# A change to a kernel

A Trainium2 kernel in raw Bass. Each change is traced through the code before it is run; then its result is given, and at the end why.

## The inputs

From the reference program:

~~~python
kernel_name = 'mk_perceiver_d2_seqx_r4_04de15'
~~~

The reference program's inputs, by name, type and shape:

~~~text
x: float32 [1, 256, 512]
ctx_2048: float32 [1, 4096, 512]
L0_xattn_ln_w: float32 [512]
L0_xattn_ln_b: float32 [512]
L0_xattn_wq: float32 [2048, 512]
L0_xattn_wq_scale: float32 []
L0_xattn_q_in_scale: float32 [512]
L0_xattn_wqx: float32 [2048, 512]
L0_xattn_wqx_scale: float32 []
L0_xattn_qx_in_scale: float32 [512]
L0_xattn_wk: float32 [1024, 512]
L0_xattn_wk_scale: float32 []
L0_xattn_k_in_scale: float32 [512]
L0_xattn_wv: float32 [1024, 512]
L0_xattn_wv_scale: float32 []
L0_xattn_v_in_scale: float32 [512]
L0_xattn_w_kv_x: float32 [2048, 512]
L0_xattn_qln_w: float32 [128]
L0_xattn_qln_b: float32 [128]
L0_xattn_kln_w: float32 [128]
L0_xattn_kln_b: float32 [128]
L0_xattn_qxln_w: float32 [128]
L0_xattn_qxln_b: float32 [128]
L0_xattn_kxln_w: float32 [128]
L0_xattn_kxln_b: float32 [128]
L0_xattn_wproj: float32 [512, 4096]
L0_xattn_proj_w_scale: float32 []
L0_xattn_proj_in_scale: float32 []
L0_xattn_proj_smooth: float32 [4096]
L0_attn_W_Q: float32 [16, 128, 512]
L0_attn_W_K: float32 [16, 128, 512]
L0_attn_W_V: float32 [16, 128, 512]
L0_attn_W_O: float32 [16, 512, 128]
L0_ffn_gate_w: float32 [2048, 512]
L0_ffn_up_w: float32 [2048, 512]
L0_ffn_down_w: float32 [512, 2048]
L1_xattn_Wq: float32 [512, 512]
L1_xattn_bq: float32 [512]
L1_xattn_Wkv: float32 [512, 1024]
L1_xattn_bkv: float32 [1024]
L1_xattn_Wp: float32 [512, 512]
L1_xattn_bp: float32 [512]
L1_attn_wq: float32 [2048, 512]
L1_attn_wk: float32 [512, 512]
L1_attn_wv: float32 [512, 512]
L1_attn_wo: float32 [512, 2048]
L1_ffn_gate_w: float32 [32, 512]
L1_ffn_w_gate_up: float32 [32, 512, 704]
L1_ffn_w_down: float32 [32, 352, 512]
L1_ffn_ws_gate_up: float32 [512, 1408]
L1_ffn_ws_down: float32 [704, 512]
~~~

## The kernel

This version passes the check below. Parts that the changes do not touch are left out, as marked.

~~~python
from contextlib import ExitStack
import concourse.bass as bass
import numpy as np
from concourse import mybir
F32 = mybir.dt.float32
BF16 = mybir.dt.bfloat16
U8 = mybir.dt.uint8
U16 = mybir.dt.uint16
U32 = mybir.dt.uint32
ALU = mybir.AluOpType
ACT = mybir.ActivationFunctionType
AX = mybir.AxisListType
P = 128
TOK = 256
NT = TOK // P
DM = 512
KC = DM // P
D = 128
SC = 4096
NCT = SC // P
NH = 16
NG = 8
EPS = 1e-5
# ... lines 24 to 27 left out
DECAY_HEADS_PER_GROUP = 4
# ... lines 29 to 35 left out
EG = 8
# ... lines 37 to 40 left out
class Stage:
# ... lines 42 to 44 left out
        self.memory = ExitStack()
        return self
    def sb(self, name, shape, dt=F32):
        return self.memory.enter_context(self.nc.sbuf_tensor(f"{self.name}_{name}", shape, dt))
    def ps(self, name, shape, dt=F32):
        return self.memory.enter_context(self.nc.psum_tensor(f"{self.name}_{name}", shape, dt))
    def sem(self, name):
        s = self.nc.alloc_semaphore(f"{self.name}_{name}")
        self.sems.append(s)
        return s
# ... lines 55 to 58 left out
class Chain:
    def __init__(self, eng, sem, base=0):
        self.eng, self.sem, self.base, self.n = eng, sem, base, 0
    def after(self, ins):
        self.n += 1
        ins.then_inc(self.sem, 1)
        self.eng.wait_ge(self.sem, self.base + self.n)
    def settle(self, ins):
        self.after(ins)
        self.n += 1
        self.eng.sem_inc(self.sem, 1)
def fp8_round(dve, link, y, power, shifted, out):
    link(dve.tensor_scalar(power.bitcast(U16), y.bitcast(U16), 0x7F80, None, ALU.bitwise_and))
# ... lines 72 to 125 stand in the diff
        q = [st.sb(f"q{e}", [P, 2, TOK]) for e in range(2)]
        k = [st.sb(f"k{e}", [P, TOK]) for e in range(2)]
        val = [st.sb(f"val{e}", [P, NT, D]) for e in range(2)]
        prob = [st.sb(f"prob{n}", [P, NT, TOK]) for n in range(4)]
        probT = [st.sb(f"probT{n}", [P, NT, TOK]) for n in range(4)]
        peak = st.sb("peak", [P, 4, NT])
# ... lines 132 to 135 left out
        scores = [st.ps(f"scores{n}", [P, NT, TOK]) for n in range(4)]
        tp = [st.ps(f"tp{u}", [P, NT, TOK]) for u in range(2)]
        out = [st.ps(f"out{e}", [P, 2, TOK]) for e in range(2)]
        names = "free staged scores shift exp norm turned probT out put dve"
        s_free, s_in, s_sc, s_sh, s_exp, s_norm, s_tp, s_pt, s_out, s_put, s_dve = (st.sem(n) for n in names.split())
        with nc.Block() as block:
            @block.gpsimd
            def _(pool):
                with pool.Fori(0, NG // 2) as i:
                    for e in range(2):
                        pool.wait_ge(s_out, i * 4 + (2 * e + 2))
                        pool.sem_inc(s_free, 1)
                        pool.wait_ge(s_free, i * 2 + (e + 1))
                        pool.tensor_copy(q[e][:, :, :], qT[:, bass.ds(i * 4 + 2 * e, 2), :]).then_inc(s_in, 1)
                        pool.tensor_copy(k[e][:, :], kT[:, bass.ds(i * 2 + e, 1), :].rearrange("p a n -> p (a n)")).then_inc(s_in, 1)
                        pool.tensor_copy(val[e][:, :, :], v[:, :, bass.ds(i * (2 * D) + e * D, D)]).then_inc(s_in, 1)
            @block.tensor
            def _(pe):
                pe.sem_inc(s_out, 4)
                pe.sem_inc(s_tp, 4)
                with pe.Fori(0, NG // 2) as i:
                    def weigh(n):
                        e, u = n // 2, n % 2
                        pe.wait_ge(s_pt, i * 4 + (n + 5))
                        if u == 0:
                            pe.wait_ge(s_put, i * 2 + (e + 1))
                        for kt in range(NT):
                            mm = pe.matmul(out[e][:, u, :], val[e][:, kt, :], probT[n][:, kt, :], start=(kt == 0), stop=(kt == 1))
                        mm.then_inc(s_out, 1)
# ... lines 165 to 225 left out
def wide_cross_attention_stage(nc, C, ctxT, s_ctx, w, s_w, wkv_dram, q_dram, vecs, inv_smooth, cat, units, early):
# ... lines 227 to 230 left out
    VR, SR = LAG + 1, LAG - 1
# ... lines 232 to 234 left out
    with Stage(nc, "wide") as st:
# ... lines 236 to 238 left out
        values = [st.sb(f"values{i}", [P, 4, D]) for i in range(VR)]
# ... lines 240 to 246 left out
        eps = st.sb("eps", [P, 1])
        stats = st.sb("stats", [P, 4, 6])
        mv = st.sb("mv", [P, 4, 2])
        std = st.sb("std", [P, 4])
        rstd = st.sb("rstd", [P, 4])
# ... lines 252 to 256 left out
        b = st.ps("turned", [P, 4, P])
# ... lines 258 to 266 left out
        with nc.Block() as block:
# ... lines 268 to 294 left out
            def _(pool):
# ... lines 296 to 298 left out
                for m in range(N):
# ... lines 300 to 305 left out
                    for j in range(lowest, 4):
# ... lines 307 to 309 left out
                        ins = pool.tensor_tensor(sums[0][:, :], before, part[:, j, :], ALU.add)
# ... lines 311 to 361 left out
                def turn(n):
                    pe.wait_ge(s_kn, n + 1)
                    if n >= 1:
                        pe.wait_ge(s_kt, n)
                    for j in range(4):
                        mm = pe.transpose(b[:, j, :], keys[n % 2][:, j, :], C["ident"][:, :])
                    mm.then_inc(s_t, 1)
# ... lines 369 to 427 left out
                def keep_values(m, h):
                    act.wait_ge(s_vp, 2 * (m - LATE) + h + 1)
                    if h == 0:
                        act.wait_ge(s_o, m - VR + 1)
                    act.copy(values[m % VR][:, 2 * h:2 * h + 2, :], a[h][:, :, D:]).then_inc(s_vk, 1)
# ... lines 433 to 572 left out
        lhs = st.sb("lhs", [P, 2 * NH, TOK], F32R)
        raw = [st.sb(f"raw{i}", [P, CH, DM]) for i in range(NRAW)]
        hi = [st.sb(f"hi{i}", [P, CH, DM], F32R) for i in range(NSPLIT)]
        lo = [st.sb(f"lo{i}", [P, CH, DM], F32R) for i in range(NSPLIT)]
        acc = [st.ps(f"acc{t}", [P, DM]) for t in range(NT)]
        s_raw = [st.sem(f"raw_loaded{i}") for i in range(NRAW)]
        s_q, s_mm, s_hi, s_lo, s_dve = (st.sem(n) for n in ("rounded", "products", "high", "low", "dve"))
        with nc.Block() as block:
            @block.sync
            def _(sp):
                for c in range(NCH):
                    if c >= NRAW:
                        sp.wait_ge(s_lo, c - NRAW + 1)
                    sp.dma_start(raw[c % NRAW][:, :, :], w_dram[c]).then_inc(s_raw[c % NRAW], 16)
            @block.scalar
            def _(act):
                for c in range(NCH // 2, NCH):
                    act.copy(lhs[:, CH * c:CH * (c + 1), :], cat[:, CH * c:CH * (c + 1), :]).then_inc(s_q, 1)
                for c in range(NCH):
                    act.wait_ge(s_raw[c % NRAW], 16 * (c // NRAW + 1))
                    if c >= NSPLIT:
                        act.wait_ge(s_mm, c - NSPLIT + 1)
                    act.copy(hi[c % NSPLIT][:, :, :], raw[c % NRAW][:, :, :]).then_inc(s_hi, 1)
# ... lines 596 to 645 left out
    wqkv, wo, deq, raw, s_w, s_wo, s_unit = loads
# ... lines 647 to 662 left out
        sc = [st.ps(f"scores{u}", [P, 3, P]) for u in range(2)]
        tp = st.ps("turned", [P, 4, P])
        op = st.ps("out", [P, 2, TOK])
        acc = [st.ps(f"acc{t}", [P, DM]) for t in range(NT)]
        names = "masks proj proj_copied scores masked shift exp inv norm turned kept probT out z acc dequantised dve"
        (s_mk, s_p, s_pc, s_sc, s_ms, s_sh, s_exp, s_inv, s_norm, s_tp, s_kept, s_pt, s_out, s_z, s_acc, s_deq, s_dve) = (
            st.sem(n) for n in names.split())
# ... lines 670 to 698 left out
            def _(pool):
                pool.memset(mask[:, :, :], 0.0).then_inc(s_mk, 1)
                pool.wait_ge(s_mk, 1)
                for b in (0, 2):
                    pool.affine_select(out=mask[:, b, :], in_=mask[:, b, :], compare_op=ALU.is_ge, fill=-1e9, base=0,
                                       pattern=[[-1, P]], channel_multiplier=1).then_inc(s_mk, 1)
# ... lines 705 to 896 left out
        xT = st.sb("xT", [P, KC, TOK])
# ... lines 898 to 905 left out
        tp = [st.ps(f"tp{e}", [P, DM]) for e in range(2)]
        acc = [st.ps(f"acc{t}", [P, DM]) for t in range(NT)]
        names = "dequantised turned copied gate_up exp used down dve"
        s_q, s_t, s_c, s_g, s_e, s_u, s_dn, s_dve = (st.sem(n) for n in names.split())
# ... lines 910 to 935 left out
                def keep(n):
                    act.wait_ge(s_t, n + 3)
                    act.copy(hT[:, n, :, :].rearrange("p a b -> p (a b)"), tp[n % 2][:, :]).then_inc(s_c, 1)
# ... lines 939 to 948 left out
                def turn(n):
                    pe.wait_ge(s_q, n + 1)
                    if n >= 2:
                        pe.wait_ge(s_c, n - 1)
                    for j in range(4):
                        mm = pe.transpose(tp[n % 2][:, j * P:(j + 1) * P], deq[n % 2][:, j * P:(j + 1) * P], C["ident"][:, :])
                    mm.then_inc(s_t, 1)
# ... lines 956 to 988 left out
            def sb(name, shape):
                return inner.enter_context(nc.sbuf_tensor(name, shape, F32))
# ... lines 991 to 998 left out
                def _(sp):
                    sp.dma_start(wqkv[0][:, :, :, :], A["wqkv0"][0]).then_inc(s_w[0], 16)
                    sp.dma_start(deq[0][:, :], early[0]).then_inc(s_unit[0], 16)
                    sp.dma_start(raw[0][:, :], A["ffn_units"][1]).then_inc(s_unit[1], 16)
                    sp.dma_start(deq[2][:, :], early[1]).then_inc(s_unit[2], 16)
                    sp.dma_start(wo[0][:, :, :], A["wo0"][0]).then_inc(s_wo[0], 16)
                    sp.dma_start(wqkv[1][:, :, :, :], A["wqkv0"][1]).then_inc(s_w[1], 16)
                    sp.dma_start(wo[1][:, :, :], A["wo0"][1]).then_inc(s_wo[1], 16)
            layernorm_stage(nc, "ln1", C, x, xT)
            causal_attention_stage(nc, C, xT, A, x, weights, early, (wqkv, wo, deq, raw, s_w, s_wo, s_unit))
        xn = memory.enter_context(nc.sbuf_tensor("xn2", [P, NT, DM], F32))
        xT = memory.enter_context(nc.sbuf_tensor("xT2", [P, KC, TOK], F32))
# ... lines 1011 to 1032 left out
        tp = [st.ps(f"tp{i}", [P, 4, TOK], BF16) for i in range(4)]
        s_mm, s_q, s_t, s_dve = (st.sem(n) for n in ("products", "rounded", "turned", "dve"))
# ... lines 1035 to 1086 left out
        values = st.sb("values", [P, NCT, P], BF16)
# ... lines 1088 to 1126 left out
        tiles = [(s[0], s[1], s[2] // 4) for s in order if s[0] == "key product" and s[2] % 4 == 0 or s[0] == "value product" and s[1] >= 1 and s[2] % 4 == 0
                 or s[0] == "finish"]
# ... lines 1129 to 1163 left out
                pool.tensor_copy(fold[:, :], C["ident"][:, 0:HD]).then_inc(s_fold, 1)
                for k in range(1, P // HD):
                    pool.wait_ge(s_fold, k)
                    pool.tensor_tensor(fold[:, :], fold[:, :], C["ident"][:, k * HD:(k + 1) * HD], ALU.add).then_inc(s_fold, 1)
# ... lines 1168 to 1315 left out
                def keep_values(c, j):
                    if j == 0:
                        act.wait_ge(s_wv, 32 * (c + 1))
                    if c >= 1:
                        act.wait_ge(s_vq, 4 * (c - 1) + j // 2 + 1)
                    act.wait_ge(s_vm, c * NS + j + 1)
                    src = a[j % 4] if c == 0 else vp
                    act.activation(vT[:, j * 512:(j + 1) * 512], src[:, :], ACT.Identity, bias=vbias[:, 0:1]).then_inc(s_vc, 1)
# ... lines 1324 to 1469 left out
def projection_stage(nc, name, zT, n_in, w_dram, bias_dram, x):
    with Stage(nc, name) as st:
        w = st.sb("w", [P, n_in, DM])
        bias = st.sb("bias", [P, DM])
        acc = [st.ps(f"acc{t}", [P, DM]) for t in range(NT)]
        s_in, s_mm, s_dve = (st.sem(n) for n in ("loaded", "products", "dve"))
        with nc.Block() as block:
            @block.sync
            def _(sp):
                sp.dma_start(w[:, :, :], w_dram).then_inc(s_in, 16)
                sp.dma_start(bias[:, :], bias_dram).then_inc(s_in, 16)
            @block.tensor
            def _(pe):
                pe.wait_ge(s_in, 32)
                for t in range(NT):
                    for j in range(n_in):
                        mm = pe.matmul(acc[t][:, :], zT[:, j, t * P:(t + 1) * P], w[:, j, :], start=(j == 0), stop=(j == n_in - 1))
                    mm.then_inc(s_mm, 1)
            @block.vector
            def _(dve):
                link = Chain(dve, s_dve).after
                dve.wait_ge(s_in, 32)
                for t in range(NT):
                    link(dve.tensor_tensor(x[:, t, :], x[:, t, :], bias[:, :], ALU.add))
                    dve.wait_ge(s_mm, t + 1)
                    link(dve.tensor_tensor(x[:, t, :], x[:, t, :], acc[t][:, :], ALU.add))
def build_int8_attention(nc, C, A, x):
    with ExitStack() as memory:
        def sb(name, shape, dt=F32):
            return memory.enter_context(nc.sbuf_tensor(name, shape, dt))
# ... lines 1500 to 1505 left out
        s_ctx = nc.alloc_semaphore("ctx_loaded_again")
        s_wq = nc.alloc_semaphore("query_weights_loaded")
        s_wk = nc.alloc_semaphore("key_weights_loaded")
        s_wv = nc.alloc_semaphore("value_weights_loaded")
        queries = ExitStack()
        xT, wq, bq = (queries.enter_context(nc.sbuf_tensor(n, shape, F32)) for n, shape in (
            ("xT3", [P, KC, TOK]), ("x_wq", [P, KC, DM]), ("x_bq", [P, DM])))
        with Stage(nc, "ctx2") as st:
            s_z = st.sem("zero")
            with nc.Block() as block:
                @block.sync
                def _(sp):
                    sp.dma_start(wq[:, :, :], A["x_wq"]).then_inc(s_wq, 16)
# ... lines 1519 to 1524 left out
                        sp.dma_start(ctxT[:, kc, :], A["ctxT"][:, kc, :]).then_inc(s_ctx, 16)
                @block.vector
                def _(dve):
                    dve.memset(qrows[:, :, :], 0.0).then_inc(s_z, 1)
        with queries:
            layernorm_stage(nc, "ln3", C, x, xT)
# ... lines 1531 to 1716 stand in the diff
    link(dve.reciprocal(e, e))
    link(dve.tensor_tensor(e, e, gate, ALU.mult))
    return dve.tensor_tensor(out, e, up, ALU.mult)
def experts_stage(nc, C, A, x, out):
    NW = 5
    NB = NE // BATCH
    TILES = [(e, f0, m) for e in range(2) for f0, m in F_TILES]
    W = P + 2 * NE
    with Stage(nc, "moe") as st:
        gw = st.sb("gw", [P, KC, NE])
        earlier = st.sb("earlier", [P, 2, P])
        before = st.sb("before", [P, NE, NE])
        limits = st.sb("limits", [P, EG + NE])
        stats = st.sb("stats", [P, NT, 6])
        mv = st.sb("mv", [P, NT, 2])
        veps = st.sb("veps", [P, NT])
        std = st.sb("std", [P, NT])
        rstd = st.sb("rstd", [P, NT])
        xn = st.sb("xn", [P, NT, DM])
        xhi = st.sb("xn_high", [P, NT, DM], F32R)
        xlo = st.sb("xn_low", [P, NT, DM], F32R)
        xT = st.sb("xT", [P, KC, TOK])
# ... lines 1739 to 1743 left out
        keep = st.sb("keep", [P, NT, EG])
# ... lines 1745 to 1754 left out
        both = [st.sb(f"both{n}", [P, 2, TOK]) for n in range(6)]
# ... lines 1756 to 1765 left out
        acc = [st.ps(f"acc{t}", [P, DM]) for t in range(NT)]
        bank = [st.ps(f"bank{i}", [P, DM]) for i in range(4)]
        py = st.ps("py", [P, DM])
# ... lines 1769 to 1772 left out
        turned = [b[:, :].rearrange("p (k n) -> p k n", k=2) for b in (py, misc)]
# ... lines 1774 to 1777 left out
        s_w = [st.sem(f"gate_up_loaded{i}") for i in range(NW)]
# ... lines 1779 to 1787 left out
        with nc.Block() as block:
# ... lines 1789 to 1823 left out
            def _(pool):
                pool.iota(places[:, :], [[1, CAP]], channel_multiplier=0, allow_small_or_imprecise_dtypes=True).then_inc(s_c, 1)
                for t in range(NT):
                    pool.tensor_copy(table[:, t, 0:P], C["ident"][:, :]).then_inc(s_c, 1)
                pool.wait_ge(s_xhi, 1)
                pool.tensor_tensor(xlo[:, :, :], xn[:, :, :], xhi[:, :, :].bitcast(F32), ALU.subtract).then_inc(s_xlo, 1)
# ... lines 1830 to 1985 left out
            def _(dve):
# ... lines 1987 to 2030 left out
                def pick(q):
                    for t in range(NT):
                        ins = dve.tensor_tensor(picks[:, q, t, :, :], places[:, :].unsqueeze(1).to_broadcast([P, BATCH, CAP]),
# ... lines 2034 to 2042 left out
                for t in range(NT):
                    pairs = table[:, t, P:].rearrange("p (e z) -> p e z", z=2)
                    link(dve.tensor_copy(pairs[:, :, 0], prob[:, t, :]))
                    ins = dve.tensor_tensor(pairs[:, :, 1], prob[:, t, :], pairs[:, :, 0].bitcast(F32), ALU.subtract)
# ... lines 2047 to 2056 left out
                def keep_places(e):
# ... lines 2058 to 2060 left out
                    dve.tensor_reduce(coef[e % 2][:, :], placed[:, :, P + 2 * e:P + 2 * e + 2], AX.XY, ALU.add).then_inc(s_coef, 1)
                    dve.tensor_copy(puts[e % 2][:, :, :], placed[:, :, 0:P]).then_inc(s_puts, 1)
                def low(e):
                    dve.wait_ge(s_yh, e + 1)
                    dve.scalar_tensor_tensor(out=ylo[e % 2][:, :], in0=py[0:CAP, :], scalar=coef[e % 2][:, 0:1],
                                             in1=yhi[e % 2][:, :].bitcast(F32), op0=ALU.mult, op1=ALU.subtract).then_inc(s_yl, 1)
# ... lines 2067 to 2070 left out
                    keep_places(e)
                    if e + 1 < NE:
                        hidden(e + 1)
                    low(e)
                dve.wait_ge(s_ret, NE)
                for t in range(NT):
# ... lines 2077 to 2085 stand in the diff
    x = {k: np.asarray(v) for k, v in inputs.items()}
    def columns(v):
        return v.reshape(-1, P).T
    def turned(w, cols):
        return w.reshape(-1, cols, w.shape[1] // P, P).transpose(0, 3, 2, 1)
    def everywhere(v):
        return np.broadcast_to(v.reshape(1, -1), (P, v.size))
    A["x"] = x["x"].reshape(NT, P, DM).transpose(1, 0, 2)
    A["ctxT"] = x["ctx_2048"].reshape(SC, KC, P).transpose(2, 1, 0)
    n = "L0_xattn_"
    A["ln2"] = np.stack([columns(x[n + "ln_w"]), columns(x[n + "ln_b"])], 1)
# ... lines 2097 to 2102 left out
        A[k] = turned(x[n + k], 512)
# ... lines 2104 to 2122 left out
    A["d_wo"] = x["L1_attn_wo"].reshape(DM, 4, 4, D).transpose(1, 3, 2, 0)
    A["m_gate"] = x["L1_ffn_gate_w"].reshape(NE, KC, P).transpose(2, 1, 0)
    ws = x["L1_ffn_ws_gate_up"].reshape(DM, 2, 2, EI).transpose(2, 0, 1, 3).reshape(2, DM, 2 * EI)
    A["m_gu"] = np.concatenate([x["L1_ffn_w_gate_up"], ws], 0).reshape(NEA, KC, P, 2 * EI).transpose(0, 2, 1, 3)
    down = np.concatenate([x["L1_ffn_w_down"], x["L1_ffn_ws_down"].reshape(2, EI, DM)], 0)
    A["m_down_a"] = down[:, 0:2 * P].reshape(NEA, 2, P, DM).transpose(0, 2, 1, 3)
    A["m_down_b"] = down[:, 2 * P:]
    A.update(constants())
    return {k: np.ascontiguousarray(v) for k, v in A.items()}
def constants():
    C = {}
# ... lines 2134 to 2150 stand in the diff
    C["before"] = np.broadcast_to((e[None, :] < e[:, None]).astype(np.float32), (P, NE, NE))
    order = [np.arange(n) for n in (EG, NE)]
    limits = [k - 0.5 - (n - 1 - i) for k, n, i in zip((TOPG, TOPK), (EG, NE), order)]
    C["limits"] = np.broadcast_to(np.concatenate(limits).astype(np.float32), (P, EG + NE))
    return C
def front_stage(nc, C, A, x, W, scales_of, qT, q_dram, kT, v):
    ln2, in_scales, scales, wscale, vecs, smooth, inv_smooth = scales_of
    HC = 4
    NRAW, NSPLIT, NMM = 3, 4, 4
    with Stage(nc, "front") as st:
        qxT = st.sb("qxT", [P, NH, TOK])
# ... lines 2162 to 2168 left out
        raw = [st.sb(f"raw{i}", [P, KC, HC * D]) for i in range(NRAW)]
        ring = [st.sb(f"split{i}", [P, 2, KC, HC * D], F32R) for i in range(NSPLIT)]
        scaled = [st.sb(f"scaled{i}", [P, HC * D]) for i in range(2)]
        xn = st.sb("xn", [P, NT, DM])
# ... lines 2173 to 2184 left out
        stats = [st.sb(f"stats{i}", [P, HC, 6]) for i in range(2)]
        mv = [st.sb(f"mv{i}", [P, HC, 2]) for i in range(2)]
        std = [st.sb(f"std{i}", [P, HC]) for i in range(2)]
        rstd = [st.sb(f"rstd{i}", [P, HC]) for i in range(2)]
        norm = [st.sb(f"norm{i}", [P, HC, D]) for i in range(2)]
        mmp = [st.ps(f"mmp{i}", [P, HC, D]) for i in range(NMM)]
        tp = [st.ps(f"tp{i}", [P, HC, D]) for i in range(4)]
        s_x, s_scale, s_vec = st.sem("x_loaded"), st.sem("in_scales_loaded"), st.sem("vectors_loaded")
        s_raw = [st.sem(f"raw_loaded{i}") for i in range(NRAW)]
# ... lines 2194 to 2197 left out
        def split(b):
            return ring[b % NSPLIT][:, 0, :, :], ring[b % NSPLIT][:, 1, :, :]
        def step_tile(s):
            return mmp[s % NMM], tp[s % 4]
        with nc.Block() as block:
# ... lines 2203 to 2227 left out
            def _(pool):
# ... lines 2229 to 2241 left out
                def low(n):
# ... lines 2243 to 2246 left out
                    ins = pool.tensor_tensor(lo[:, kc, :], scaled[n % 2][:, :], hi[:, kc, :].bitcast(F32), ALU.subtract)
# ... lines 2248 to 2277 left out
                def turn(s):
                    pe.wait_ge(s_norm, s + 1)
                    if s >= 4:
                        pe.wait_ge(s_put, s - 3)
                    for h in range(HC):
                        mm = pe.transpose(tp[s % 4][:, h, :], norm[s % 2][:, h, :], C["ident"][:, :])
                    mm.then_inc(s_tp, 1)
# ... lines 2285 to 2315 left out
                def put(s):
                    _, _, ln, dst, i = blocks[s // 2]
                    act.wait_ge(s_tp, s + 1)
                    act.activation(dst[:, 4 * i:4 * i + 4, s % 2 * P:(s % 2 + 1) * P], tp[s % 4][:, :, :], ACT.Identity,
                                   bias=vecs[:, ln[1]:ln[1] + 1], scale=vecs[:, ln[0]:ln[0] + 1]).then_inc(s_put, 1)
# ... lines 2321 to 2430 left out
    tiles = [t for n in range(3) for t in (("key", n), ("value", n))] + [("key", n) for n in range(3, ns)] + [("value", n) for n in range(3, ns)]
# ... lines 2432 to 2509 left out
        def sb(name, shape, dt=F32):
            return memory.enter_context(nc.sbuf_tensor(name, shape, dt))
        x = sb("x_res", [P, NT, DM])
        ident = sb("ident", [P, P])
        ident16 = sb("ident16", [P, P], BF16)
        C = {"ident": ident, "ident16": ident16}
# ... lines 2516 to 2519 left out
                def _(sp):
                    sp.dma_start(x[:, :, :], A["x"]).then_inc(s_in, 16)
                    sp.wait_ge(s_in, 16)
                @block.gpsimd
                def _(pool):
                    pool.memset(ident[:, :], 0.0).then_inc(s_c, 1)
                    pool.wait_ge(s_c, 1)
                    pool.affine_select(out=ident[:, :], in_=ident[:, :], compare_op=ALU.not_equal, fill=1.0, base=0,
                                       pattern=[[-1, P]], channel_multiplier=1).then_inc(s_c, 1)
                    pool.wait_ge(s_c, 2)
                    pool.tensor_copy(ident16[:, :], ident[:, :]).then_inc(s_c, 1)
# ... lines 2531 to 2536 left out
        def sb(name, shape, dt=F32):
            return memory.enter_context(nc.sbuf_tensor(name, shape, dt))
# ... lines 2539 to 2562 left out
                        def _(sp):
                            sp.dma_start(w[0][:, :, :], A["wkvx"][0]).then_inc(s_w[0], 16)
                            for kc in range(KC):
                                sp.dma_start(ctxT[:, kc, :], A["ctxT"][:, kc, :]).then_inc(s_ctx, 16)
# ... lines 2567 to 2576 left out
    A = {k: nc.dram_tensor(f"hbm_{k}", v.shape, mybir.dt.from_np(v.dtype), kind="ExternalInput").ap()
         for k, v in arrays.items()}
# ... lines 2579 to 2582 left out
~~~

## The check

Each version is built for the chip and then run in the instruction-level simulator with its race detector on. The run must end, and the outputs must be finite and agree with the reference within bounds. A version can fail by a data race, a semaphore race, a deadlock, NaN or inf, wrong values, a read of memory that it has not written, or a refusal by the build. The simulator fills memory that was never written with NaN and refuses most reads of bytes that still belong to an earlier tile. The race detector takes semaphore waits and drains, with what follows from them, as order. Queue order serves between TensorE's matmuls and transposes, except in the row-tile case below; on another engine it does not order a compute instruction's write after an earlier compute instruction's read, whatever the distance. It also counts as data races, when nothing orders them, two engines on one PSUM bank and 32-partition quadrant, reads included; two matmuls from different row tiles of one tiling mode into one bank and quadrant; and two Pool instructions in which different Q7 cores both read or both write the same 16 partitions, the cores being counted from each operand's start partition. A wait on an engine's compute instruction covers its earlier compute instructions. Most reads of SBUF or PSUM bytes last written under another tensor's name are refused, padding included.

## Change 1, to the kernel above

~~~diff
--- before.py
+++ after.py
@@ -72,54 +72,52 @@
     link(dve.tensor_scalar(power, power, FP8_LEAST_NORMAL, ROUND_FP8, ALU.max, ALU.mult))
     link(dve.tensor_tensor(shifted, y, power, ALU.add))
     link(dve.tensor_tensor(out, shifted, power, ALU.subtract))
-def layernorm_stage(nc, name, C, x, xT, xn=None, second=None):
+def layernorm_stage(nc, name, C, x, xT, xn=None, loads=None):
     with Stage(nc, name) as st:
         keep = xn if xn is not None else st.sb("xn", [P, NT, DM])
         stats = st.sb("stats", [P, NT, 6])
         mv = st.sb("mv", [P, NT, 2])
-        veps = st.sb("veps", [P, NT])
+        eps = st.sb("eps", [P, 1])
         std = st.sb("std", [P, NT])
         rstd = st.sb("rstd", [P, NT])
-        tp = [st.ps(f"tp{i}", [P, 2, TOK]) for i in range(2)]
-        s_var, s_std, s_norm, s_tp, s_dve = (st.sem(n) for n in ("var", "std", "norm", "tp", "dve"))
-        rounds = 2 if second is not None else 1
+        tp = [st.ps(f"tp{t}", [P, KC, P]) for t in range(NT)]
+        s_eps, s_var, s_std, s_norm, s_tp, s_dve = (st.sem(n) for n in ("eps", "var", "std", "norm", "tp", "dve"))
         with nc.Block() as block:
+            @block.sync
+            def _(sp):
+                if loads is not None:
+                    loads(sp)
+            @block.gpsimd
+            def _(pool):
+                pool.memset(eps[:, :], EPS).then_inc(s_eps, 1)
             @block.vector
             def _(dve):
                 link = Chain(dve, s_dve).after
-                for r in range(rounds):
-                    src = x if r == 0 else keep
-                    for t in range(NT):
-                        link(dve.bn_stats(stats[:, t, :], src[:, t, :]))
-                        link(dve.bn_aggr(mv[:, t, :], stats[:, t, :]))
-                    dve.tensor_scalar(veps[:, :], mv[:, :, 1], EPS, None, ALU.add).then_inc(s_var, 1)
-                    dve.wait_ge(s_std, r + 1)
-                    link(dve.reciprocal(rstd[:, :], std[:, :]))
-                    for t in range(NT):
-                        link(dve.tensor_scalar(keep[:, t, :], src[:, t, :], mv[:, t, 0:1], rstd[:, t:t + 1],
-                                               ALU.subtract, ALU.mult))
-                dve.nop().then_inc(s_norm, 1)
-                dve.wait_ge(s_tp, 1)
-                for kc in range(KC):
-                    src = tp[kc // 2][:, kc % 2, :]
-                    if second is None:
-                        link(dve.tensor_copy(xT[:, kc, :], src))
-                    else:
-                        link(dve.tensor_scalar(xT[:, kc, :], src, second[0][:, kc:kc + 1],
-                                               second[1][:, kc:kc + 1], ALU.mult, ALU.add))
+                for t in range(NT):
+                    link(dve.bn_stats(stats[:, t, :], x[:, t, :]))
+                    dve.bn_aggr(mv[:, t, :], stats[:, t, :]).then_inc(s_var, 1)
+                for t in range(NT):
+                    dve.wait_ge(s_std, t + 1)
+                    link(dve.reciprocal(rstd[:, t:t + 1], std[:, t:t + 1]))
+                    dve.tensor_scalar(keep[:, t, :], x[:, t, :], mv[:, t, 0:1], rstd[:, t:t + 1], ALU.subtract, ALU.mult) \
+                       .then_inc(s_norm, 1)
+                dve.wait_ge(s_tp, NT)
+                dve.tensor_copy(xT[:, :, P:], tp[1][:, :, :])
             @block.scalar
             def _(act):
-                for r in range(rounds):
-                    act.wait_ge(s_var, r + 1)
-                    act.activation(std[:, :], veps[:, :], ACT.Sqrt).then_inc(s_std, 1)
+                act.wait_ge(s_eps, 1)
+                for t in range(NT):
+                    act.wait_ge(s_var, t + 1)
+                    act.activation(std[:, t:t + 1], mv[:, t, 1:2], ACT.Sqrt, bias=eps[:, 0:1]).then_inc(s_std, 1)
+                act.wait_ge(s_tp, 1)
+                act.copy(xT[:, :, 0:P], tp[0][:, :, :])
             @block.tensor
             def _(pe):
-                pe.wait_ge(s_norm, 1)
-                for kc in range(KC):
-                    for t in range(NT):
-                        mm = pe.transpose(tp[kc // 2][:, kc % 2, t * P:(t + 1) * P],
-                                          keep[:, t, kc * P:(kc + 1) * P], C["ident"][:, :])
-                mm.then_inc(s_tp, 1)
+                for t in range(NT):
+                    pe.wait_ge(s_norm, t + 1)
+                    for kc in range(KC):
+                        mm = pe.transpose(tp[t][:, kc, :], keep[:, t, kc * P:(kc + 1) * P], C["ident"][:, :])
+                    mm.then_inc(s_tp, 1)
 def self_attention_stage(nc, C, qT, kT, v, inv_smooth, cat):
     scale = D**-0.5
     with Stage(nc, "self") as st:
@@ -1531,186 +1529,175 @@
             int8_queries_stage(nc, C, wq, bq, s_wq, xT, qrows, qscale)
         int8_cross_attention_stage(nc, C, A, ctxT, s_ctx, (wk, wv, kbias, vbias, s_wk, s_wv), qrows, qscale, outT)
         projection_stage(nc, "xout", outT, 4, A["x_wp"], A["x_bp"], x)
-def decay_attention_stage(nc, C, xT, A, x):
+def decay_attention_stage(nc, C, xT, A, x, loads):
     HG = DECAY_HEADS_PER_GROUP
     NGR = NH // HG
+    wq, wkv, wo, decay, rope, s_c, s_w, s_wo = loads
     with Stage(nc, "decay") as st:
-        wq = st.sb("wq", [P, KC, HG * D])
-        wkv = st.sb("wkv", [P, KC, 2 * D])
-        wo = st.sb("wo", [P, HG, DM])
-        decay = st.sb("decay", [P, HG, NT, TOK])
-        rope = st.sb("rope", [P, 2, TOK])
-        perm = st.sb("perm", [P, P])
-        zeros = st.sb("zeros", [P, DM])
-        raw = [st.sb(f"raw{i}", [P, TOK]) for i in range(2)]
+        turned = [st.sb(f"turned{i}", [P, TOK]) for i in range(2)]
         cosp = [st.sb(f"cosp{i}", [P, TOK]) for i in range(2)]
         sinp = [st.sb(f"sinp{i}", [P, TOK]) for i in range(2)]
-        keyT = st.sb("keyT", [P, TOK])
+        keyT = [st.sb(f"keyT{i}", [P, TOK]) for i in range(2)]
+        val = [st.sb(f"val{i}", [P, NT, D]) for i in range(2)]
         query = [st.sb(f"query{i}", [P, TOK]) for i in range(2)]
-        val = st.sb("val", [P, NT, D])
-        sc = [st.sb(f"sc{i}", [P, NT, TOK]) for i in range(2)]
+        sc = [st.sb(f"sc{i}", [P, 3, P]) for i in range(2)]
         z = [st.sb(f"z{i}", [P, TOK]) for i in range(2)]
         pq = [st.ps(f"pq{i}", [P, TOK]) for i in range(2)]
-        pr = st.ps("pr", [P, TOK])
-        psc = [st.ps(f"psc{i}", [P, NT, TOK]) for i in range(2)]
+        pv = st.ps("pv", [P, NT, D])
+        psc = [st.ps(f"psc{i}", [P, 3, P]) for i in range(2)]
         po = st.ps("po", [P, TOK])
         acc = [st.ps(f"acc{t}", [P, DM]) for t in range(NT)]
-        s_c, s_w, s_wo = st.sem("constants"), st.sem("w_loaded"), st.sem("wo_loaded")
-        names = "zero proj raw rot rotated scores decayed out z acc val dve"
-        (s_zero, s_p, s_raw, s_rot, s_rd, s_s, s_sd, s_o, s_z, s_acc, s_v, s_dve) = (st.sem(n) for n in names.split())
-        NX = HG + 1
+        names = "projected turned cosine sine rotated values val scores faded out z acc added"
+        (s_p, s_tn, s_cos, s_sin, s_rd, s_v, s_val, s_s, s_sd, s_o, s_z, s_acc, s_add) = (st.sem(n) for n in names.split())
+        tiles = [t for g in range(NGR) for t in [("key", g)] + [("query", HG * g + h) for h in range(HG)]]
+        tile_of = {t: n for n, t in enumerate(tiles)}
         with nc.Block() as block:
             @block.sync
             def _(sp):
-                sp.dma_start(rope[:, :, :], A["rope"]).then_inc(s_c, 16)
-                sp.dma_start(perm[:, :], A["perm"]).then_inc(s_c, 16)
-                with sp.Fori(0, NGR) as g:
-                    sp.wait_ge(s_p, g * NX + 1)
-                    sp.dma_start(wq[:, :, :], A["d_wq"][bass.ds(g, 1)].rearrange("a p k n -> (a p) k n")).then_inc(s_w, 16)
-                    sp.dma_start(wkv[:, :, :], A["d_wkv"][bass.ds(g, 1)].rearrange("a p k n -> (a p) k n")).then_inc(s_w, 16)
-                    sp.wait_ge(s_acc, g * HG + 1)
-                    sp.dma_start(wo[:, :, :], A["d_wo"][bass.ds(g, 1)].rearrange("a p k n -> (a p) k n")).then_inc(s_wo, 16)
-                    sp.dma_start(decay[:, :, :, :], A["decay"][bass.ds(g, 1)].rearrange("a p h t n -> (a p) h t n")).then_inc(s_wo, 16)
-            @block.gpsimd
-            def _(pool):
-                pool.memset(zeros[:, :], 0.0).then_inc(s_zero, 1)
+                for g in range(2, NGR):
+                    sp.wait_ge(s_p, tile_of["query", HG * (g - 1) - 1] + 1)
+                    sp.wait_ge(s_v, g - 1)
+                    sp.dma_start(wq[g % 2][:, :, :], A["d_wq"][g]).then_inc(s_w[g % 2], 16)
+                    sp.dma_start(wkv[g % 2][:, :, :], A["d_wkv"][g]).then_inc(s_w[g % 2], 16)
+                    sp.wait_ge(s_sd, HG * (g - 1))
+                    sp.dma_start(decay[g % 2][:, :, :, :], A["decay"][g]).then_inc(s_wo[g % 2], 16)
+                    sp.wait_ge(s_acc, HG * (g - 1))
+                    sp.dma_start(wo[g % 2][:, :, :], A["d_wo"][g]).then_inc(s_wo[g % 2], 16)
             @block.tensor
             def _(pe):
-                for started in (s_p, s_acc, s_s, s_o):
-                    pe.sem_inc(started, 1)
-                pe.wait_ge(s_zero, 1)
-                pe.wait_ge(s_c, 32)
-                for t in range(NT):
-                    pe.matmul(acc[t][:, :], C["ident"][:, :], zeros[:, :], start=True, stop=False, skip_group_check=True)
-                with pe.Fori(0, NGR) as g:
-                    pe.wait_ge(s_w, g * 32 + 32)
-                    def project(n):
-                        pe.wait_ge(s_raw, g * NX + max(n - 1, 0) + 1)
+                def project(tile):
+                    what, i = tile
+                    n = tile_of[tile]
+                    g = i if what == "key" else i // HG
+                    if what == "key":
+                        pe.wait_ge(s_w[g % 2], 32 * (g // 2 + 1))
+                    if n >= 2:
+                        pe.wait_ge(s_cos, n - 1)
+                        pe.wait_ge(s_tn, n - 1)
+                    for kc in range(KC):
+                        lhs = wkv[g % 2][:, kc, 0:D] if what == "key" else wq[g % 2][:, kc, i % HG * D:(i % HG + 1) * D]
+                        mm = pe.matmul(pq[n % 2][:, :], lhs, xT[:, kc, :], start=(kc == 0), stop=(kc == KC - 1))
+                    mm.then_inc(s_p, 1)
+                def values(g):
+                    if g >= 1:
+                        pe.wait_ge(s_val, g)
+                    for t in range(NT):
                         for kc in range(KC):
-                            lhs = wkv[:, kc, 0:D] if n == 0 else wq[:, kc, (n - 1) * D:n * D]
-                            mm = pe.matmul(pq[n % 2][:, :], lhs, xT[:, kc, :], start=(kc == 0), stop=(kc == KC - 1))
-                        mm.then_inc(s_p, 1)
-                    def rotate(n):
-                        pe.wait_ge(s_raw, g * NX + n + 1 + 1)
-                        pe.wait_ge(s_rd, g * NX + n + 1)
-                        pe.matmul(pr[:, :], perm[:, :], raw[n % 2][:, :], start=True, stop=True).then_inc(s_rot, 1)
-                    def values():
-                        pe.wait_ge(s_sd, g * HG + 1)
-                        for t in range(NT):
-                            for kc in range(KC):
-                                mm = pe.matmul(psc[1][:, t, 0:D], xT[:, kc, t * P:(t + 1) * P], wkv[:, kc, D:],
-                                               start=(kc == 0), stop=(kc == KC - 1))
-                        mm.then_inc(s_v, 1)
-                    def scores(h):
-                        pe.wait_ge(s_rd, g * NX + h + 2 + 1)
-                        if h >= 1:
-                            pe.wait_ge(s_v, g * 2 + 2)
-                        pe.wait_ge(s_sd, g * HG + max(h - 1, 0) + 1)
-                        for jt in range(NT):
-                            mm = pe.matmul(psc[h % 2][:, jt, :], keyT[:, jt * P:(jt + 1) * P], query[h % 2][:, :],
-                                           start=True, stop=True)
-                        mm.then_inc(s_s, 1)
-                    def weigh(h):
-                        pe.wait_ge(s_v, g * 2 + 2)
-                        pe.wait_ge(s_sd, g * HG + h + 1 + 1)
-                        pe.wait_ge(s_z, g * HG + h + 1)
-                        for jt in range(NT):
-                            mm = pe.matmul(po[:, :], val[:, jt, :], sc[h % 2][:, jt, :], start=(jt == 0), stop=(jt == NT - 1))
-                        mm.then_inc(s_o, 1)
-                    def output(h):
-                        if h == 0:
-                            pe.wait_ge(s_wo, g * 32 + 32)
-                        pe.wait_ge(s_z, g * HG + h + 1 + 1)
-                        for t in range(NT):
-                            mm = pe.matmul(acc[t][:, :], z[h % 2][:, t * P:(t + 1) * P], wo[:, h, :], start=False, stop=False,
-                                           skip_group_check=True)
-                        mm.then_inc(s_acc, 1)
-                    project(0)
-                    project(1)
-                    rotate(0)
-                    values()
-                    rotate(1)
-                    project(2)
-                    rotate(2)
-                    scores(0)
-                    project(3)
-                    rotate(3)
-                    scores(1)
-                    weigh(0)
-                    project(4)
-                    rotate(4)
-                    output(0)
-                    weigh(1)
-                    scores(2)
-                    output(1)
-                    scores(3)
-                    weigh(2)
-                    output(2)
-                    weigh(3)
-                    output(3)
+                            mm = pe.matmul(pv[:, t, :], xT[:, kc, t * P:(t + 1) * P], wkv[g % 2][:, kc, D:],
+                                           start=(kc == 0), stop=(kc == KC - 1))
+                    mm.then_inc(s_v, 1)
+                def scores(h):
+                    pe.wait_ge(s_rd, tile_of["query", h] + 1)
+                    if h >= 2:
+                        pe.wait_ge(s_sd, h - 1)
+                    key = keyT[h // HG % 2]
+                    pe.matmul(psc[h % 2][:, 0:2, :], key[:, 0:P], query[h % 2][:, :].rearrange("p (a b) -> p a b", b=P), start=True, stop=True)
+                    pe.matmul(psc[h % 2][:, 2, :], key[:, P:], query[h % 2][:, P:], start=True, stop=True).then_inc(s_s, 1)
+                def weigh(h):
+                    g = h // HG
+                    if h % HG == 0:
+                        pe.wait_ge(s_val, g + 1)
+                    pe.wait_ge(s_sd, h + 1)
+                    if h >= 1:
+                        pe.wait_ge(s_z, h)
+                    pe.matmul(po[:, 0:P], val[g % 2][:, 0, :], sc[h % 2][:, 0, :], start=True, stop=True)
+                    for jt in range(NT):
+                        mm = pe.matmul(po[:, P:], val[g % 2][:, jt, :], sc[h % 2][:, 1 + jt, :], start=(jt == 0), stop=(jt == NT - 1))
+                    mm.then_inc(s_o, 1)
+                def output(h):
+                    g = h // HG
+                    if h % HG == 0:
+                        pe.wait_ge(s_wo[g % 2], 32 * (g // 2 + 1))
+                    pe.wait_ge(s_z, h + 1)
+                    for t in range(NT):
+                        mm = pe.matmul(acc[t][:, :], z[h % 2][:, t * P:(t + 1) * P], wo[g % 2][:, h % HG, :],
+                                       start=(h == 0), stop=(h == NH - 1))
+                    mm.then_inc(s_acc, 1)
+                project(("key", 0))
+                for n in range(NH + 3):
+                    if n < NH:
+                        project(("query", n))
+                        if n % HG == 0:
+                            values(n // HG)
+                        if n % HG == HG - 1 and n + 1 < NH:
+                            project(("key", n // HG + 1))
+                    if 1 <= n <= NH:
+                        scores(n - 1)
+                    if 2 <= n <= NH + 1:
+                        weigh(n - 2)
+                    if n >= 3:
+                        output(n - 3)
             @block.scalar
             def _(act):
-                for started in (s_raw, s_z):
-                    act.sem_inc(started, 1)
-                with act.Fori(0, NGR) as g:
-                    def keep(n):
-                        act.wait_ge(s_p, g * NX + n + 1 + 1)
-                        act.wait_ge(s_rd, g * NX + max(n - 1, 0) + 1)
-                        act.copy(raw[n % 2][:, :], pq[n % 2][:, :]).then_inc(s_raw, 1)
-                    def put(h):
-                        act.wait_ge(s_o, g * HG + h + 1 + 1)
-                        act.wait_ge(s_acc, g * HG + max(h - 1, 0) + 1)
-                        act.copy(z[h % 2][:, :], po[:, :]).then_inc(s_z, 1)
-                    keep(0)
-                    keep(1)
-                    act.wait_ge(s_v, g * 2 + 1)
-                    act.copy(val[:, :, :], psc[1][:, :, 0:D]).then_inc(s_v, 1)
-                    keep(2)
-                    keep(3)
-                    put(0)
-                    keep(4)
-                    put(1)
-                    put(2)
-                    put(3)
+                def turn(tile):
+                    n = tile_of[tile]
+                    act.wait_ge(s_p, n + 1)
+                    if n >= 2:
+                        act.wait_ge(s_sin, n - 1)
+                    act.copy(turned[n % 2][0:D // 2, :], pq[n % 2][D // 2:D, :])
+                    act.copy(turned[n % 2][D // 2:D, :], pq[n % 2][0:D // 2, :]).then_inc(s_tn, 1)
+                def keep_values(g):
+                    act.wait_ge(s_v, g + 1)
+                    if g >= 2:
+                        act.wait_ge(s_o, HG * (g - 1))
+                    act.copy(val[g % 2][:, :, :], pv[:, :, :]).then_inc(s_val, 1)
+                def put(h):
+                    act.wait_ge(s_o, h + 1)
+                    if h >= 2:
+                        act.wait_ge(s_acc, h - 1)
+                    act.copy(z[h % 2][:, :], po[:, :]).then_inc(s_z, 1)
+                turn(("key", 0))
+                for n in range(NH + 2):
+                    if n < NH:
+                        turn(("query", n))
+                        if n % HG == 0:
+                            keep_values(n // HG)
+                        if n % HG == HG - 1 and n + 1 < NH:
+                            turn(("key", n // HG + 1))
+                    if n >= 2:
+                        put(n - 2)
             @block.vector
             def _(dve):
-                for started in (s_rd, s_sd):
-                    dve.sem_inc(started, 1)
-                PER = NX
-                dve.wait_ge(s_c, 32)
-                with dve.Fori(0, NGR) as g:
-                    chain = Chain(dve, s_dve, g * PER)
-                    link = chain.after
-                    def rotate(n):
-                        dve.wait_ge(s_raw, g * NX + n + 1 + 1)
-                        dve.tensor_tensor(cosp[n % 2][:, :], raw[n % 2][:, :], rope[:, 0, :], ALU.mult)
-                        dve.wait_ge(s_rot, g * NX + n + 1)
-                        link(dve.tensor_tensor(sinp[n % 2][:, :], pr[:, :], rope[:, 1, :], ALU.mult))
-                        if n == 0:
-                            dve.wait_ge(s_s, g * HG + 1)
-                        else:
-                            dve.wait_ge(s_s, g * HG + max(n - 2, 0) + 1)
-                        dst = keyT if n == 0 else query[(n - 1) % 2]
-                        dve.tensor_tensor(dst[:, :], cosp[n % 2][:, :], sinp[n % 2][:, :], ALU.add).then_inc(s_rd, 1)
-                    def fade(h):
-                        if h == 0:
-                            dve.wait_ge(s_wo, g * 32 + 32)
-                        dve.wait_ge(s_s, g * HG + h + 1 + 1)
-                        dve.wait_ge(s_o, g * HG + max(h - 1, 0) + 1)
-                        dve.tensor_tensor(sc[h % 2][:, :, :], psc[h % 2][:, :, :], decay[:, h, :, :], ALU.mult).then_inc(s_sd, 1)
-                    rotate(0)
-                    rotate(1)
-                    rotate(2)
-                    fade(0)
-                    rotate(3)
-                    fade(1)
-                    rotate(4)
-                    fade(2)
-                    fade(3)
-                    assert chain.n == PER, chain.n
-                dve.wait_ge(s_acc, NH + 1)
+                def rotate(tile):
+                    what, i = tile
+                    n = tile_of[tile]
+                    dve.wait_ge(s_p, n + 1)
+                    if n >= 2:
+                        dve.wait_ge(s_rd, n - 1)
+                    dve.tensor_tensor(cosp[n % 2][:, :], pq[n % 2][:, :], rope[:, 0, :], ALU.mult).then_inc(s_cos, 1)
+                    dve.wait_ge(s_tn, n + 1)
+                    dve.tensor_tensor(sinp[n % 2][:, :], turned[n % 2][:, :], rope[:, 1, :], ALU.mult).then_inc(s_sin, 1)
+                    dve.wait_ge(s_cos, n + 1)
+                    dve.wait_ge(s_sin, n + 1)
+                    if what == "key":
+                        dst = keyT[i % 2]
+                        if i >= 2:
+                            dve.wait_ge(s_s, HG * (i - 1))
+                    else:
+                        dst = query[i % 2]
+                        if i >= 2:
+                            dve.wait_ge(s_s, i - 1)
+                    dve.tensor_tensor(dst[:, :], cosp[n % 2][:, :], sinp[n % 2][:, :], ALU.add).then_inc(s_rd, 1)
+                def fade(h):
+                    g = h // HG
+                    if h % HG == 0:
+                        dve.wait_ge(s_wo[g % 2], 32 * (g // 2 + 1))
+                    dve.wait_ge(s_s, h + 1)
+                    if h >= 2:
+                        dve.wait_ge(s_o, h - 1)
+                    dve.tensor_tensor(sc[h % 2][:, :, :], psc[h % 2][:, :, :], decay[g % 2][:, h % HG, :, :], ALU.mult).then_inc(s_sd, 1)
+                dve.wait_ge(s_c, 16)
+                rotate(("key", 0))
+                for n in range(NH + 1):
+                    if n < NH:
+                        rotate(("query", n))
+                        if n % HG == HG - 1 and n + 1 < NH:
+                            rotate(("key", n // HG + 1))
+                    if n >= 1:
+                        fade(n - 1)
+                dve.wait_ge(s_acc, NH)
                 for t in range(NT):
-                    dve.tensor_tensor(x[:, t, :], x[:, t, :], acc[t][:, :], ALU.add)
+                    dve.tensor_tensor(x[:, t, :], x[:, t, :], acc[t][:, :], ALU.add).then_inc(s_add, 1)
 SILU_LINKS = 3
 def silu_product(dve, link, e, gate, up, out):
     link(dve.tensor_scalar(e, e, 1.0, None, ALU.add))
@@ -2077,9 +2064,27 @@
                     dve.tensor_tensor(x[:, t, :], x[:, t, :], acc[t][:, :], ALU.add).then_inc(s_add, 1)
 def build_last(nc, C, A, x, out):
     with ExitStack() as memory:
-        xT = memory.enter_context(nc.sbuf_tensor("xT4", [P, KC, TOK], F32))
-        layernorm_stage(nc, "ln4", C, x, xT)
-        decay_attention_stage(nc, C, xT, A, x)
+        def sb(name, shape):
+            return memory.enter_context(nc.sbuf_tensor(name, shape, F32))
+        xT = sb("xT4", [P, KC, TOK])
+        HG = DECAY_HEADS_PER_GROUP
+        wq = [sb(f"decay_wq{e}", [P, KC, HG * D]) for e in range(2)]
+        wkv = [sb(f"decay_wkv{e}", [P, KC, 2 * D]) for e in range(2)]
+        wo = [sb(f"decay_wo{e}", [P, HG, DM]) for e in range(2)]
+        decay = [sb(f"decay_decay{e}", [P, HG, 3, P]) for e in range(2)]
+        rope = sb("decay_rope", [P, 2, TOK])
+        s_c = nc.alloc_semaphore("rope_loaded")
+        s_w, s_wo = ([nc.alloc_semaphore(f"decay_{n}_loaded{e}") for e in range(2)] for n in ("w", "wo"))
+        def loads(sp):
+            for e in range(2):
+                sp.dma_start(wkv[e][:, :, :], A["d_wkv"][e]).then_inc(s_w[e], 16)
+                sp.dma_start(wq[e][:, :, :], A["d_wq"][e]).then_inc(s_w[e], 16)
+                if e == 0:
+                    sp.dma_start(rope[:, :, :], A["rope"]).then_inc(s_c, 16)
+                sp.dma_start(decay[e][:, :, :, :], A["decay"][e]).then_inc(s_wo[e], 16)
+                sp.dma_start(wo[e][:, :, :], A["d_wo"][e]).then_inc(s_wo[e], 16)
+        layernorm_stage(nc, "ln4", C, x, xT, loads=loads)
+        decay_attention_stage(nc, C, xT, A, x, (wq, wkv, wo, decay, rope, s_c, s_w, s_wo))
     experts_stage(nc, C, A, x, out)
 def arrange(inputs):
     A = {}
@@ -2134,17 +2139,14 @@
     inv_freq = 1.0 / 10000.0 ** (np.arange(0, D, 2, dtype=np.float32) / np.float32(D))
     freq = np.arange(TOK, dtype=np.float32)[:, None] * inv_freq[None, :].astype(np.float32)
     turn = np.concatenate([freq, freq], 1).T
-    C["rope"] = np.stack([np.cos(turn), np.sin(turn)], 1).astype(np.float32)
-    perm = np.zeros((P, P), np.float32)
-    half = np.arange(P // 2)
-    perm[half + P // 2, half] = -1.0
-    perm[half, half + P // 2] = 1.0
-    C["perm"] = perm
+    sign = np.where(np.arange(D) < D // 2, -1.0, 1.0)[:, None]
+    C["rope"] = np.stack([np.cos(turn), sign * np.sin(turn)], 1).astype(np.float32)
     i = np.arange(TOK)
     lam = 2.0 ** (-8.0 * np.arange(1, NH + 1) / NH)
     gap = i[None, :] - i[:, None]
     decay = np.where(gap >= 0, np.exp(-lam[:, None, None] * np.maximum(gap, 0)), 0.0).astype(np.float32)
-    C["decay"] = decay.reshape(4, 4, NT, P, TOK).transpose(0, 3, 1, 2, 4)
+    decay = decay.reshape(4, 4, NT, P, NT, P)
+    C["decay"] = np.stack([decay[:, :, 0, :, 0], decay[:, :, 0, :, 1], decay[:, :, 1, :, 1]], 3).transpose(0, 2, 1, 3, 4)
     r = np.arange(P)
     C["earlier"] = np.stack([(r[:, None] < r[None, :]).astype(np.float32), np.ones((P, P), np.float32)], 1)
     e = np.arange(NE)
~~~

### Trace

1. Hunks in order.
- `layernorm_stage`: `second`/`rounds` become `loads`. `veps` becomes `eps` [P,1], filled by Pool. `tp[t]` is [P,KC,P], 2048 bytes. `s_eps` is new. ACT and DVE each copy half of `xT`. The sync queue runs `loads`.
- `decay_attention_stage`: weights come in from outside as pairs. `raw`, `perm`, `pr`, `zeros` go. `turned`, `pv`, paired `keyT`/`val` and `sc`/`psc` of [P,3,P] arrive. Dynamic loops become static ones, with semaphores `s_cos`, `s_sin`, `s_tn`, `s_val`, `s_add`.
- `build_last`: allocates the weights, `s_c`, `s_w[2]`, `s_wo[2]`, and defines `loads`.
- `constants`: signed sine rows in `rope`, no `perm`, and `decay` cut to three blocks.

2. Layernorm, t=0. `bn_stats` is linked, then `bn_aggr` raises `s_var` to 1. ACT waits `s_eps` 1 and `s_var` 1, writes `std[:,0:1]` and raises `s_std`. DVE waits `s_std` 1, so `mv` is covered through ACT's wait. `rstd` is linked before `tensor_scalar` reads it. PE waits `s_norm` 1 and writes four transposes into `tp[0]`. At t=1 the counts are 2.

3. Do the two layernorm evacuations collide? ACT reads `tp[0]` after `s_tp` 1, while PE may be writing `tp[1]`, and DVE reads `tp[1]` after `s_tp` 2. Each tile is 4 x 128 x 4 = 2048 bytes, one whole bank, so the banks differ. The writes go to columns 0:128 and 128:256 of `xT`, which are disjoint. Neither final copy has an increment. The old decay stage also ended on an unincremented DVE write of `x`, with the next stage reading it. The Stage exit lines are left out, so the block-end order cannot be quoted.

4. Loads. Per e, `s_w[e]` gets 16+16 and `s_wo[e]` gets 16+16. PE waits `32 * (g // 2 + 1)`: 32 for g=0, 64 for g=2. The refill for g=2 waits `s_p` >= `tile_of["query",3]`+1 = 5 and `s_v` >= 1, covering every reader of `wq[0]` and `wkv[0]`. For g=3 it is 10 and 2. `decay[0]` waits `s_sd` 4 and `wo[0]` waits `s_acc` 4, which match heads 0 to 3.

5. Could a g=2 increment meet PE's first wait `s_wo[0]` >= 32 in `output(0)`? The g=2 decay load needs `s_sd` 4, so fade(3), so scores(3), which PE issues at n=4. `output(0)` and its wait stand at n=3 on the same queue. For `s_wo[1]`, the g=3 load needs fade(7), so scores(7) at n=8, while `output(4)` waits at n=7. Both are ordered.

6. Tile numbering: key 0 = 0, queries 0..3 = 1..4, key 1 = 5, query 4 = 6. PE, ACT and DVE all follow this order. The last query is tile 19. No index leaves its list.

7. Who touches `pq`? PE's `project` for tile 0 writes `pq[0]` and sets `s_p` to 1. DVE's `rotate` does `dve.wait_ge(s_p, n + 1)`, then `dve.tensor_tensor(cosp[n % 2][:, :], pq[n % 2][:, :], rope[:, 0, :], ALU.mult)`. ACT's `turn` does `act.wait_ge(s_p, n + 1)`, then `act.copy(turned[n % 2][0:D // 2, :], pq[n % 2][D // 2:D, :])` and the copy for the other half. Both engines read the same PSUM tensor. Together ACT's two copies cover all four quadrants, and DVE's read covers all four as well.

8. Does any wait put one of those reads after the other? For n=0, DVE has also passed `s_c` 16; ACT waits for `s_p` 1 only. ACT's next candidate, `s_sin, n - 1`, applies from n=2 and names tile n-2. DVE's `s_rd, n - 1` also names tile n-2. DVE's `dve.wait_ge(s_tn, n + 1)` stands after the cosine instruction has been issued, so it orders the sine product behind ACT, but not the cosine product of that tile. ACT never waits on `s_cos`. The reads of `pq[n % 2]` for one tile are therefore unordered.

9. The same at a middle tile, n=6 (query 4): ACT waits `s_p` 7 and `s_sin` 5; DVE waits `s_p` 7 and `s_rd` 5. Both sets are met before either read, with nothing between the two. At the last tile, n=19, the waits are `s_p` 20, `s_sin` 18 and `s_rd` 18, with the same gap. The removed code had only ACT read `pq` (`act.copy(raw[n % 2]...)`), and DVE took `raw` from SBUF. PSUM in the Trainium skill says ScalarE-read with VectorE-read on one bank and quadrant raises the collision error, and the check counts reads. This is a PSUM bank conflict on all 20 tiles.

10. Remaining PSUM. Bank count if each tensor takes a bank: `pq` 2, `pv` 1, `psc` 2, `po` 1, `acc` 2, total 8, the same as before. `psc` is 3 x 128 x 4 = 1536 bytes. Its second `start=True` clears bits, not data, and the first product is already complete. The halves of `po` are sequential groups. `pv` is read by ACT after `s_v` and rewritten after `s_val`. `scores(h)` waits `s_sd` h-1, which is fade(h-2), so `psc` is safe. `weigh(h)` waits `s_z` h before rewriting `po`.

11. SBUF reuse. `cosp`/`sinp` wait on `s_rd` n-1. `turned` waits on `s_sin` n-1. `query[i%2]` waits on `s_s` i-1. `keyT` for i=2 waits on `s_s` 4, the last head on key 0. `val` for g=2 waits on `s_o` 4. `z` waits on `s_acc` h-1. All close at the right tile.

12. Deadlock? At PE n=4, project of tile 6 needs `s_cos` 5 and `s_tn` 5 (query 3). DVE reaches that after fade(1), which needs scores(1), issued at n=2. ACT reaches it after put(0), which needs weigh(0), also at n=2. `fade(8)` needs `wo[0]` reloaded after `output(3)` at n=6, before scores(8) at n=9. No cycle appears.

13. Values. `turned` rows 0:64 hold rows 64:128 and are multiplied by -sin; rows 64:128 hold rows 0:64 with +sin. This equals the old `perm` product. `decay` has axes g,h,jt,p,it,n; the three kept blocks are (0,0), (0,1), (1,1), matching `psc` columns 0, 1 and 2, and block (1,0) is zero by causality. ACT's copies start at partitions 0 and 64, both quadrant starts. The new weights total 16+8+16+12+2 KiB = 54 KiB, with a 4 KiB `xT`, well inside the space.

14. Weighing: the rest of the rewrite closes, and nothing printed suggests an earlier build refusal. The forecast is a data race at the first tile of the decay stage, between DVE's cosine product and ACT's half-swap copies on `pq[0]`. It needs no unlucky schedule, because no wait orders the pair.

Verdict before the run: it fails with a data race (chance of passing: 4 in 100).

### Result

The version failed with a data race.

~~~text
PsumBankConflict: PSUM bank conflict (core 0): Activation READ(decay_pq0) and the earlier DVE READ(decay_pq0) both use PSUM bank 0, partitions 64-95, and nothing orders them: the earlier instruction is DVE instruction #3169 and engine Activation is only synchronized with DVE instructions through #3168.
Prior Instruction I-20416 : DVE TensorTensor wait:S[decay_projected]>=1 out=[dt.float32@decay_cosp0_set:[[256, 128], [1, 256]]] in=[dt.float32@decay_pq0_set:[[256, 128], [1, 256]], dt.float32@decay_rope_set:[[512, 128], [1, 256]]] op=AluOpType.mult  update:S[decay_cosine]++1
Current Instruction I-20279 : ACT TensorCopy wait:S[decay_projected]>=1 out=[dt.float32@decay_turned0_set:[[256, 64], [1, 256]]] in=[dt.float32@decay_pq0_set+16384:[[256, 64], [1, 256]]] 
~~~

## Trying a fix

Steps 7 to 9 found this: `decay_pq0`, bank 0, is read by DVE instruction #3169, the cosine product, and by ACT's copy on partitions 64-95, both behind `decay_projected` 1 only. The repair can order the pair; DVE's existing `s_tn` wait does so one line earlier.

~~~diff
--- before.py
+++ after.py
@@ -1665,6 +1665,6 @@
                     if n >= 2:
                         dve.wait_ge(s_rd, n - 1)
+                    dve.wait_ge(s_tn, n + 1)
                     dve.tensor_tensor(cosp[n % 2][:, :], pq[n % 2][:, :], rope[:, 0, :], ALU.mult).then_inc(s_cos, 1)
-                    dve.wait_ge(s_tn, n + 1)
                     dve.tensor_tensor(sinp[n % 2][:, :], turned[n % 2][:, :], rope[:, 1, :], ALU.mult).then_inc(s_sin, 1)
                     dve.wait_ge(s_cos, n + 1)
~~~

`s_tn` at n + 1 covers both of ACT's copies of tile n, so DVE reads `pq[n % 2]` only after them. ACT's next read of that bank follows `project` of tile n + 2, which waits for the cosine. `turn` never waits for its own tile's cosine, so no cycle appears, and no count or space changes. `pv`, `po`, `psc` and `acc` have one reading engine each. The remaining risk is a fault that the first one hid, in the new stage or its values. Chance of passing: 90 in 100.

The patched version passed the check.

The pass confirms that waiting for `s_tn` at n + 1 before the cosine product orders DVE's read of `pq[n % 2]` behind both of ACT's copies, with no deadlock and with values within bounds; the patched version was not run on a chip. The patch cures the fault; the cosine product of a tile can no longer start before ACT has made both of its copies of that tile. One word of the cause is too strong, "only": DVE had also passed `dve.wait_ge(s_c, 16)`, which does not order it against ACT.

## Why change 1 failed

The rule that decides the case stands in the check and in the PSUM page of the Trainium skill: two engines on one bank and quadrant collide, reads included. Before the change only ACT read `pq`, and DVE took `raw` from SBUF behind `s_raw`. A chip would be harmed when the reads overlap: the page measured `PSUM_COLLISION` and wrong data for ScalarE against VectorE reads. This kernel on a chip: not run.

The trace in hindsight. The forecast was right. Steps 7 to 9 decided it, and they hold: they recheck tiles 6 and 19, whose counts (7 and 5; 20 and 18) recount correctly.

Also recounted: refill waits 5 and 10, eight banks before and after, 1536 bytes for `psc`, 54 KiB of weights. Step 3 left the order at the block's end open because the Stage exit lines are left out; the patched version's pass leaves no complaint from the checker there, but shows nothing of the chip. The trace named no second fault, and the run of the patched version showed none.

To carry over. When a rewrite lets a second engine read or write a PSUM tensor directly, check that the two engines' accesses to each bank and quadrant that they share are ordered, reads included; a shared wait on the producer does not order the two against each other, and reuse waits that name tile n-2 do not help.
